# A change to a kernel

A Trainium2 kernel in raw Bass. Each change is traced through the code before it is run; then its result is given, and at the end why.

## The inputs

From the reference program:

~~~python
kernel_name = 'mk_vit_tower_postln_d2_tok_img1024_r4_d89858'
~~~

The reference program's inputs, by name, type and shape:

~~~text
x: float32 [16, 96, 96, 3]
L0_tok_W_proj: float32 [256, 768]
L0_tok_b_proj: float32 [256]
L0_tok_pos_emb: float32 [36, 256]
L0_attn_Wk: float32 [256, 256]
L0_attn_Wq: float32 [256, 256]
L0_attn_Wv: float32 [256, 256]
L0_attn_Wu: float32 [256, 256]
L0_attn_kln_w: float32 [16]
L0_attn_kln_b: float32 [16]
L0_attn_qln_w: float32 [16]
L0_attn_qln_b: float32 [16]
L0_ffn_cn_w1: float32 [256, 256]
L0_ffn_cn_b1: float32 [256]
L0_ffn_cn_w2: float32 [256, 128]
L0_ffn_cn_b2: float32 [128]
L0_ffn_cn_w3: float32 [128, 64]
L0_ffn_cn_b3: float32 [64]
L0_ffn_cn_w4: float32 [64, 1]
L0_ffn_cn_b4: float32 [1]
L0_ffn_gc_w1: float32 [256, 128]
L0_ffn_gc_b1: float32 [128]
L0_ffn_gc_w2: float32 [128, 64]
L0_ffn_gc_b2: float32 [64]
L0_ffn_gc_w3: float32 [64, 1]
L0_ffn_gc_b3: float32 [1]
L0_ffn_adaptive_range: float32 [1]
L1_attn_Wq: float32 [256, 256]
L1_attn_bq: float32 [256]
L1_attn_Wk: float32 [256, 256]
L1_attn_bk: float32 [256]
L1_attn_Wv: float32 [256, 256]
L1_attn_bv: float32 [256]
L1_attn_Wo: float32 [256, 256]
L1_attn_bo: float32 [256]
L1_ffn_Wr: float32 [256, 64]
L1_ffn_br: float32 [64]
L1_ffn_Wup: float32 [64, 256, 64]
L1_ffn_bup: float32 [64, 64]
L1_ffn_Wgate: float32 [64, 256, 64]
L1_ffn_bgate: float32 [64, 64]
L1_ffn_Wdown: float32 [64, 64, 256]
L1_ffn_bdown: float32 [64, 256]
~~~

## The kernel

This version passes the check below. Parts that the changes do not touch are left out, as marked.

~~~python
from contextlib import ExitStack
import numpy as np
import concourse.bass as bass
from concourse import mybir
F32 = mybir.dt.float32
F32R = mybir.dt.float32r
ALU = mybir.AluOpType
ACT = mybir.ActivationFunctionType
AX = mybir.AxisListType
P = 128
B, SEQ, E = 16, 36, 256
NT = B * SEQ
HALF = NT // 2
EC = E // P
KD = 768 // P
HEADS, HD = 16, 16
HPC = P // HD
QP = 64
PAIRS = B // 2
TRI = 3
NTRI = 6
TT, TTN = 96, 6
NX, XH = 64, 64
XP = NX // 2
GROUP = 64
NG = NT // GROUP
NGH = (NG + 1) // 2
BUDGET = NG * 16
EPS = 1e-5
NEG = -1e30
CYCLES = 3
WU = 2 * XP
WS = 4
HS = 4
HEAD = 1
LAG = 2
AHEAD = 3
TURN = {"scores": 9, "shift": 43, "sums": 48, "groups": 50, "selected": 70, "counts": 78, "total": 101}
FB = 6
CST = {}
def _constants():
    parts = []
    at = 0
    def put(name, a):
        nonlocal at
        full = np.zeros((P, a.shape[1]), np.float32)
        full[:a.shape[0]] = a
        CST[name] = (at, a.shape[1])
        parts.append(full)
        at += a.shape[1]
    p = np.arange(P)
    same_head = (p[:, None] // HD == p[None, :] // HD).astype(np.float32)
    put("ident", np.eye(P, dtype=np.float32))
    put("center", np.eye(P, dtype=np.float32) - same_head / HD)
    put("head_mean", same_head / HD)
    put("all_mean", np.full((P, P), 1.0 / E, np.float32))
    put("ones", np.ones((P, P), np.float32))
    put("same_half", (p[:, None] // NX == p[None, :] // NX).astype(np.float32))
    put("same_expert", (p[:, None] % NX == p[None, :] % NX).astype(np.float32))
    put("to_both", (p[:, None] == p[None, :] % NX).astype(np.float32))
    put("to_second", ((p[:, None] + NX) == p[None, :]).astype(np.float32))
    h = np.arange(E) // HD
    put("v_mask", (h[None, :] % TRI == (np.arange(TRI * SEQ) // SEQ)[:, None]).astype(np.float32))
    q = p % QP
    causal = np.where((np.arange(SEQ)[None, :] > q[:, None]) & (q[:, None] < SEQ), NEG, 0.0)
    put("causal", causal.astype(np.float32))
    put("head_of", (p[:, None] // HD == np.arange(HPC)[None, :]).astype(np.float32))
    put("sign", np.where(p < 64, 1.0, -1.0).astype(np.float32)[:, None])
    put("minus_sign", np.where(p < 64, -1.0, 1.0).astype(np.float32)[:, None])
    put("eps", np.full((P, 1), EPS, np.float32))
    half = HD // 2
    inv = (np.float32(1.0) / np.float32(10000.0) ** (np.arange(0, HD, 2, dtype=np.float32) / np.float32(HD))).astype(np.float32)
    ang = (np.arange(SEQ, dtype=np.float32)[None, :] * inv[:, None]).astype(np.float32)
    put("cos", np.cos(ang)[p % half])
    put("sin", np.sin(ang)[p % half] * np.where(p % HD < half, -1.0, 1.0)[:, None].astype(np.float32))
    put("before", (np.arange(NX)[None, :] < (p % NX)[:, None]).astype(np.float32))
    return np.concatenate(parts, axis=1)
CONST = _constants()
PAR = ["kln_w", "kln_b", "qln_w", "qln_b", "b_proj", "b_proj1", "cn_b1", "cn_b11", "cn_b2", "cn_b3", "cn_b4",
       "gc_b1", "gc_b2", "gc_b3", "ar", "bq", "bq1", "bk", "bk1", "bv", "bv1", "bo", "bo1"]
PCOL = {n: i for i, n in enumerate(PAR)}
NPAR = len(PAR)
SHUFFLE = [p - 8 if p % 16 >= 8 else p + 8 for p in range(32)]
def build(nc, d, out):
    ctx = ExitStack()
    with ctx:
        def sb(name, shape, dt=F32):
            return ctx.enter_context(nc.sbuf_tensor(name, shape, dt))
        def sem(name):
            return ctx.enter_context(nc.semaphore(name))
        ps = ctx.enter_context(nc.psum_tensor("ps", [P, 8, 512], F32))
        big_at = -(-nc.sbuf_base // 32) * 32
        big = sb("big", [P, EC * HPC * NT])
        tmp = sb("tmp", [P, 4224])
        cst = sb("cst", [P, CONST.shape[1]])
        par = sb("par", [P, NPAR])
        posb = sb("posb", [P, EC, SEQ])
        into = sb("into", [P, 4 * EC * E + WU * E])
        wa0 = into[:, 0:4 * EC * E].rearrange("p (m c n) -> p m c n", m=4, c=EC)
        wa1 = wa0
        w_in = into[:, 4 * EC * E:].rearrange("p (u c n) -> p u c n", c=EC, n=P)
        hh = into[:, 0:XP * NT].rearrange("p (x n) -> p x n", n=NT)
        cw = sb("cw", [P, 2 * E + 2 * P + 64 + P])
        gw = sb("gw", [P, 2 * P + 64 + P])
        wr = sb("wr", [P, EC, NX])
        br = sb("br", [TT, NX])
        bdown = sb("bdown", [P, E])
        bup = sb("bup", [P, XP])
        bgate = sb("bgate", [P, XP])
        wdown = sb("wdown", [P, XP, E])
        ha = sb("ha", [P, EC, NT])
        hb = sb("hb", [P, EC, NT])
        res = sb("res", [P, EC, NT])
        xc = sb("xc", [P, EC, NT])
        qt = sb("qt", [P, EC, NT + QP])
        kc = res
        def part(area, at, *shape, rows=P):
            n = int(np.prod(shape))
            flat = area[0:rows, at:at + n]
            if len(shape) == 1:
                return flat
            axes = "abcd"[:len(shape)]
            return flat.rearrange(f"p ({' '.join(axes)}) -> p {' '.join(axes)}",
                                  **{x: k for x, k in zip(axes[1:], shape[1:])})
        patches = part(big, 0, KD, NT)
        w_proj = part(big, KD * NT, KD, E)
        wkc = part(big, KD * (NT + E), 2, EC, E)
        kb = part(big, 0, EC, HPC, NT)
        sq = part(tmp, 0, EC, NT)
        sd = part(tmp, EC * NT, EC, NT)
        rs = part(tmp, 2 * EC * NT, EC, NT)
        scal = sb("scal", [P, 2, HPC])
        xr = sb("xr", [P, 2, EC, TRI * SEQ])
        vm = part(tmp, 0, 2, 2, E, rows=TRI * SEQ)
        ssb = part(tmp, 1024, 2, HEADS, SEQ)
        pt = part(tmp, 2176, 2, NTRI, P, rows=TRI * SEQ)
        osb = part(tmp, 3712, 2, E)
        psb = sb("psb", [P, 2, NTRI * TRI, SEQ])
        mx = sb("mx", [P, 2, HEADS])
        sm = sb("sm", [P, 2, HEADS])
        rc = sb("rc", [P, 2, HEADS])
        cx = sb("cx", [P, EC, NT])
        g1 = part(big, 0, EC, NT)
        g2 = part(big, 2 * NT, NT)
        g3 = part(big, 3 * NT, NT, rows=64)
        th = part(big, 4 * NT, NT)
        co = part(big, 5 * NT, NT)
        gsum = sb("gsum", [P, EC, B])
        gg1 = sb("gg1", [P, B])
        gg2 = sb("gg2", [64, B])
        gth = sb("gth", [P, B])
        gco = sb("gco", [P, 2])
        cg = sb("cg", [P, B])
        nk = NG - 1
        lg = part(tmp, 0, TTN, NX, rows=TT)
        sc = part(tmp, 384, TTN // 2, 2, NX, rows=TT)
        se = part(tmp, 768, HALF)
        wk = part(tmp, 1056, HALF)
        srt = part(tmp, 1344, HALF)
        alt = part(tmp, 3648, HALF)
        junk = part(tmp, 1632, NT)
        junk2 = part(tmp, 2208, NT)
        cum = part(tmp, 1632, 2, HALF)
        ine = part(tmp, 2208, 2, HALF)
        mask = part(tmp, 2784, HALF)
        msc = part(tmp, 3072, HALF)
        rden = part(tmp, 3360, HALF)
        ma = cx[0:NX, 0, :]
        mb = cx[0:NX, 1, :]
        dg = kc[0:NX, 0, :].rearrange("p (g e) -> p g e", e=NX)
        mask2 = kc[:, 1, 0:HALF]
        eq = part(big, 0, nk, HALF)
        gt = part(big, nk * HALF, nk, HALF)
        lm = sb("lm", [TT, TTN])
        ls = sb("ls", [TT, TTN])
        lr = sb("lr", [TT, TTN])
        st = sb("st", [NX, 2 * NG])
        st2 = sb("st2", [P, 2 * NG])
        st3 = sb("st3", [P, NGH])
        rank = sb("rank", [P, 2 * NGH])
        sel = sb("sel", [P, NG])
        sel2 = sb("sel2", [P, NG])
        dsel = sb("dsel", [P, NG])
        cnt = sb("cnt", [P, 2 * nk])
        base = sb("base", [P, nk])
        fs_dram = nc.dram_tensor("fs_dram", (NX, NT), F32, kind="Internal").ap()
        fb = part(tmp, 0, FB, NT)
        fst = sb("fst", [P, HALF])
        uu = qt[:].rearrange("p c n -> p (c n)")[:, 0:2 * NT].rearrange("p (s n) -> p s n", s=2)
        vv = hb
        hw = [xc[:, 0], xc[:, 1], part(tmp, FB * NT, NT)]
        h_parts = nc.alloc_sbuf_tensor_at("h_parts", [P, HS, 2, NT], F32R, offset=big_at)
        before = xc[:].rearrange("p c n -> p (c n)")[:, 0:2 * NT - NX]
        parts = nc.alloc_sbuf_tensor_at("parts", [P, 2 * EC * NT + WS * 2 * E], F32R, offset=big_at + 4 * 2 * nk * HALF)
        x_hi = parts[:, 0:EC * NT].rearrange("p (c n) -> p c n", c=EC)
        x_lo = parts[:, EC * NT:2 * EC * NT].rearrange("p (c n) -> p c n", c=EC)
        w_parts = parts[:, 2 * EC * NT:].rearrange("p (s part n) -> p s part n", s=WS, part=2)
        ofin = part(big, 0, TTN, E, rows=TT)
        bn = sb("bn", [TT, TTN, 6])
        ag = sb("ag", [TT, TTN, 2])
        sdf = sb("sdf", [TT, TTN])
        rsf = sb("rsf", [TT, TTN])
        def C(name, rows=P):
            a, n = CST[name]
            return cst[0:rows, a:a + n]
        def par_col(name, rows=P):
            return par[0:rows, PCOL[name]:PCOL[name] + 1]
        ident = C("ident")
        s_ld_cst = sem("s_ld_cst")
        s_ld_par = sem("s_ld_par")
        s_ld_pos = sem("s_ld_pos")
        s_ld_a0k = sem("s_ld_a0k")
        s_ld_a0v = sem("s_ld_a0v")
        s_ld_cn = sem("s_ld_cn")
        s_ld_gc = sem("s_ld_gc")
        s_ld_a1 = sem("s_ld_a1")
        s_ld_wr = sem("s_ld_wr")
        s_ld_misc = sem("s_ld_misc")
        s_ld_in = sem("s_ld_in")
        s_ld_down = sem("s_ld_down")
        s_w_psum = sem("s_w_psum")
        s_w_ready = sem("s_w_ready")
        s_tok_psum = sem("s_tok_psum")
        s_h0_ready = sem("s_h0_ready")
        s_kraw = sem("s_kraw")
        s_qraw = sem("s_qraw")
        s_kcopy = sem("s_kcopy")
        s_sq_k = sem("s_sq_k")
        s_sq_q = sem("s_sq_q")
        s_kvar = sem("s_kvar")
        s_qvar = sem("s_qvar")
        s_sd_k = sem("s_sd_k")
        s_sd_q = sem("s_sd_q")
        s_qk_ready = sem("s_qk_ready")
        s_xr_ready = sem("s_xr_ready")
        s_fs_stored = sem("s_fs_stored")
        s_s_psum = sem("s_s_psum")
        s_s_read = sem("s_s_read")
        s_sub_ready = sem("s_sub_ready")
        s_p_ready = sem("s_p_ready")
        s_v_psum = sem("s_v_psum")
        s_vm_ready = sem("s_vm_ready")
        s_turn_psum = sem("s_turn_psum")
        s_turned = sem("s_turned")
        s_o_psum = sem("s_o_psum")
        s_o_ready = sem("s_o_ready")
        s_rs_done = sem("s_rs_done")
        s_u_psum = sem("s_u_psum")
        s_r_ready = sem("s_r_ready")
        s_mean_psum = sem("s_mean_psum")
        s_xc_ready = sem("s_xc_ready")
        s_sqn_ready = sem("s_sqn_ready")
        s_var_psum = sem("s_var_psum")
        s_sdn_ready = sem("s_sdn_ready")
        s_x_ready = sem("s_x_ready")
        s_pool_ready = sem("s_pool_ready")
        s_gsum_ready = sem("s_gsum_ready")
        s_g1p = sem("s_g1p")
        s_g1r = sem("s_g1r")
        s_g2p = sem("s_g2p")
        s_g2r = sem("s_g2r")
# ... lines 262 to 275 left out
        s_lg_exp = sem("s_lg_exp")
        s_sc_ready = sem("s_sc_ready")
        s_tr_psum = sem("s_tr_psum")
        s_se_ready = sem("s_se_ready")
        s_srt_ready = sem("s_srt_ready")
        s_sh_psum = sem("s_sh_psum")
        s_m_ready = sem("s_m_ready")
        s_st_ready = sem("s_st_ready")
        s_st_psum = sem("s_st_psum")
        s_dg_ready = sem("s_dg_ready")
        s_g_psum = sem("s_g_psum")
        s_d_ready = sem("s_d_ready")
        s_rank_ready = sem("s_rank_ready")
        s_d_psum = sem("s_d_psum")
        s_cnt_ready = sem("s_cnt_ready")
        s_cnt_psum = sem("s_cnt_psum")
        s_mk_ready = sem("s_mk_ready")
        s_sum_psum = sem("s_sum_psum")
        s_fs_ready = sem("s_fs_ready")
        s_ug_psum = sem("s_ug_psum")
        s_ug_ready = sem("s_ug_ready")
        s_hh_ready = sem("s_hh_ready")
        s_xhi_ready = sem("s_xhi_ready")
        s_xlo_ready = sem("s_xlo_ready")
        s_whi_ready = sem("s_whi_ready")
        s_wlo_ready = sem("s_wlo_ready")
        s_hw_ready = sem("s_hw_ready")
        s_hhi_ready = sem("s_hhi_ready")
        s_hlo_ready = sem("s_hlo_ready")
        s_y_psum = sem("s_y_psum")
        s_y_ready = sem("s_y_ready")
        s_ag_ready = sem("s_ag_ready")
        s_yt_psum = sem("s_yt_psum")
        s_out_ready = sem("s_out_ready")
        s_stored = sem("s_stored")
        s_dve_n = sem("s_dve_n")
        s_act_n = sem("s_act_n")
        s_pool_n = sem("s_pool_n")
        s_ld_x = [sem(f"s_ld_x{i}") for i in range(3)]
        s_fb_ld = [sem(f"s_fb_ld{i}") for i in range(FB)]
        block = ctx.enter_context(nc.Block())
        def hs_(half):
            return slice(half * HALF, (half + 1) * HALF)
        def split(ap):
            return ap.rearrange("p (b t) -> p b t", t=SEQ)
        @block.sync
        def _(sp):
            sp.dma_start(cst[:], d["cst"]).then_inc(s_ld_cst, 16)
            sp.dma_start(par[:], d["par"]).then_inc(s_ld_par, 16)
            sp.dma_start(wa0[:, 0:2], d["wa0"][:, 0:2]).then_inc(s_ld_a0k, 16)
            for i in range(3):
                sp.dma_start(w_proj[:, 2 * i:2 * i + 2], d["w_proj"][:, 2 * i:2 * i + 2]).then_inc(s_ld_x[i], 16)
                sp.dma_start(patches[:, 2 * i:2 * i + 2], d["patches"][:, 2 * i:2 * i + 2]).then_inc(s_ld_x[i], 16)
            sp.dma_start(posb[:], d["pos"]).then_inc(s_ld_pos, 16)
            sp.dma_start(wa0[:, 2:4], d["wa0"][:, 2:4]).then_inc(s_ld_a0v, 16)
            sp.dma_start(cw[:], d["cw"]).then_inc(s_ld_cn, 16)
            sp.dma_start(gw[:], d["gw"]).then_inc(s_ld_gc, 16)
            sp.dma_start(wr[:], d["wr"]).then_inc(s_ld_wr, 16)
            sp.dma_start(br[:], d["br"]).then_inc(s_ld_wr, 16)
            sp.dma_start(bdown[:], d["bdown"]).then_inc(s_ld_misc, 16)
            sp.dma_start(bup[:], d["bup"]).then_inc(s_ld_misc, 16)
            sp.dma_start(bgate[:], d["bgate"]).then_inc(s_ld_misc, 16)
            sp.dma_start(into[:, 4 * EC * E:], d["w_in"]).then_inc(s_ld_in, 16)
            sp.dma_start(wdown[:], d["wdown"]).then_inc(s_ld_down, 16)
            sp.wait_ge(s_u_psum, 1)
            sp.dma_start(wa1[:], d["wa1"]).then_inc(s_ld_a1, 16)
            sp.wait_ge(s_fs_ready, 1)
            for half in range(2):
                sp.dma_start(fs_dram[:, hs_(half)], fst[NX * half:NX * half + NX, :]).then_inc(s_fs_stored, 16)
            sp.wait_ge(s_fs_stored, 32)
            for p in range(XP):
                if p >= FB:
                    sp.wait_ge(s_hw_ready, p - FB + 1)
                for j in range(2):
                    sp.dma_start(fb[XH * j:XH * j + XH, p % FB, :],
                                 fs_dram[2 * p + j:2 * p + j + 1, :].to_broadcast([XH, NT])).then_inc(s_fb_ld[p % FB], 16)
            for i in range(TTN):
                sp.wait_ge(s_out_ready, i + 1)
                sp.dma_start(out[i * TT:(i + 1) * TT, :], ofin[:, i, :]).then_inc(s_stored, 16)
            sp.wait_ge(s_stored, 16 * TTN)
        cw1 = cw[:, 0:2 * E].rearrange("p (c n) -> p c n", c=EC)
        cw2 = cw[:, 2 * E:2 * E + 2 * P].rearrange("p (c n) -> p c n", c=EC)
        cw3 = cw[:, 2 * E + 2 * P:2 * E + 2 * P + 64]
        cw4 = cw[0:64, 2 * E + 2 * P + 64:2 * E + 2 * P + 64 + P]
        gw1 = gw[:, 0:2 * P].rearrange("p (c n) -> p c n", c=EC)
        gw2 = gw[:, 2 * P:2 * P + 64]
        gw3 = gw[0:64, 2 * P + 64:2 * P + 64 + P]
        def layer_in(layer):
            return ha if layer == 0 else hb
        def pass_io(cy):
            return [(hb, res), (res, xc), (xc, res)][cy]
        @block.tensor
        def _(pe):
            def proj(w, x, bank, half_first=True):
                for half in range(2):
                    for c in range(EC):
                        for k in range(EC):
                            ins = pe.matmul(ps[:, bank + 2 * c + half, 0:HALF], w[:, k, c * P:(c + 1) * P],
                                            x[:, k, hs_(half)], start=(k == 0), stop=(k == EC - 1))
                return ins
            pe.wait_ge(s_ld_cst, 16)
            pe.wait_ge(s_ld_a0k, 16)
            for m in range(2):
                for ci in range(EC):
                    for co_ in range(EC):
                        ins = pe.matmul(ps[:, 4 + m, ci * E + co_ * P:ci * E + co_ * P + P],
                                        wa0[:, m, co_, ci * P:(ci + 1) * P], C("center"), start=True, stop=True)
                ins.then_inc(s_w_psum, 1)
            for k in range(KD):
                if k % 2 == 0:
                    pe.wait_ge(s_ld_x[k // 2], 32)
                for half in range(2):
                    for c in range(EC):
                        ins = pe.matmul(ps[:, 2 * c + half, 0:HALF], w_proj[:, k, c * P:(c + 1) * P],
                                        patches[:, k, hs_(half)], start=(k == 0), stop=(k == KD - 1))
            ins.then_inc(s_tok_psum, 1)
            def norm_stats(n):
                for half in range(2):
                    pe.wait_ge(s_r_ready, 2 * n + half + 1)
                    for c in range(EC):
                        ins = pe.matmul(ps[:, 4 + half, 0:HALF], C("all_mean"), res[:, c, hs_(half)],
                                        start=(c == 0), stop=(c == EC - 1))
                    ins.then_inc(s_mean_psum, 1)
                for half in range(2):
                    pe.wait_ge(s_sqn_ready, 2 * n + half + 1)
                    for c in range(EC):
                        ins = pe.matmul(ps[:, 6 + half, 0:HALF], C("all_mean"), sq[:, c, hs_(half)],
                                        start=(c == 0), stop=(c == EC - 1))
                    ins.then_inc(s_var_psum, 1)
            def attention(layer):
                x = layer_in(layer)
                w = wa0 if layer == 0 else wa1
                if layer == 0:
                    pe.wait_ge(s_w_ready, 2)
                    pe.wait_ge(s_h0_ready, 4)
                    proj(wkc[:, 0], x, 0).then_inc(s_kraw, 1)
                    proj(wkc[:, 1], x, 4).then_inc(s_qraw, 1)
                    for m, (psum, squares) in enumerate(((s_kvar, s_sq_k), (s_qvar, s_sq_q))):
                        pe.wait_ge(squares, 1)
                        pe.wait_ge(s_kcopy, m + 1)
                        buf = sq if m == 0 else sd
                        for half in range(2):
                            for c in range(EC):
                                ins = pe.matmul(ps[:, 4 * m + 2 * c + half, 0:HALF], C("head_mean"),
                                                buf[:, c, hs_(half)], start=True, stop=True)
                        ins.then_inc(psum, 1)
# ... lines 422 to 426 left out
                pe.wait_ge(s_ld_a0v, 16)
                def scores(n, i):
                    if i >= 2:
                        pe.wait_ge(s_s_read if layer == 0 else s_sub_ready, n - 1)
                    for j in range(2):
                        b = 2 * i + j
                        for c in range(EC):
                            ins = pe.matmul(ps[QP * j:QP * j + QP, 2 * (i % 2) + c, 0:HPC * SEQ],
                                            qt[:, c, b * SEQ:b * SEQ + QP], kb[:, c, :, b * SEQ:(b + 1) * SEQ],
                                            start=True, stop=True)
                    ins.then_inc(s_s_psum, 1)
                def values(n, i):
                    if n:
                        pe.wait_ge(s_vm_ready, n)
                    for j in range(2):
                        pe.wait_ge(s_xr_ready, 2 * n + j + 1)
                        for k in range(EC):
                            ins = pe.matmul(ps[0:TRI * SEQ, 6, j * E:(j + 1) * E], xr[:, j, k, :], w[:, 2, k, :],
                                            start=(k == 0), stop=(k == EC - 1))
                    ins.then_inc(s_v_psum, 1)
# ... lines 447 to 460 left out
                def weigh(n):
                    pe.wait_ge(s_turned, n + layer + 1)
                    pe.wait_ge(s_vm_ready, n + 1)
                    if n:
                        pe.wait_ge(s_o_ready, n)
                    for j in range(2):
                        for t in range(NTRI):
                            a, b_ = TRI * HD * t, min(TRI * HD * (t + 1), E)
                            ins = pe.matmul(ps[QP * j:QP * j + QP, 7, a:b_], pt[:, n % 2, t, QP * j:QP * j + QP],
                                            vm[:, n % 2, j, a:b_], start=True, stop=True)
                    ins.then_inc(s_o_psum, 1)
                n0 = PAIRS * layer
                pe.wait_ge(s_qk_ready, layer + 1)
                for i in range(PAIRS + 2):
                    if i < PAIRS:
                        scores(n0 + i, i)
                    if i >= 1:
                        turn(i - 1)
# ... lines 479 to 528 left out
            def route(step):
                if step == "scores":
                    pe.wait_ge(s_sc_ready, 1)
                    for i in range(TTN // 2):
                        ins = pe.transpose(ps[:, 3, i * TT:(i + 1) * TT],
                                           sc[:, i, :, :].rearrange("p h e -> p (h e)"), ident[0:TT, 0:TT])
                    ins.then_inc(s_tr_psum, 1)
                elif step == "shift":
                    pe.wait_ge(s_srt_ready, 1)
                    pe.matmul(ps[0:NX, 2, 0:HALF], ident[:, NX:P], srt[:], start=True, stop=True).then_inc(s_sh_psum, 1)
                elif step == "sums":
                    pe.wait_ge(s_st_ready, 1)
                    pe.matmul(ps[:, 1, 0:2 * NG], both, st[:], start=True, stop=True).then_inc(s_st_psum, 1)
                elif step == "groups":
                    pe.wait_ge(s_dg_ready, 1)
                    for j, bank in enumerate((0, 2)):
                        pe.matmul(ps[:, bank, 0:HALF], C("ones", NX),
                                  dg[:].rearrange("p g e -> p (g e)")[:, hs_(j)], start=True, stop=True)\
                          .then_inc(s_g_psum, 1)
                elif step == "selected":
                    pe.wait_ge(s_d_ready, 2)
                    pe.matmul(ps[:, 1, 0:NG], C("same_expert"), sel[:], start=True, stop=True).then_inc(s_d_psum, 1)
                elif step == "counts":
                    pe.wait_ge(s_cnt_ready, nk)
                    pe.matmul(ps[:, 2, 0:nk], C("same_expert"), cnt[:, 0:nk], start=True, stop=False)
                    pe.matmul(ps[:, 2, 0:nk], C("to_second"), cnt[:, nk:2 * nk], start=False, stop=True)\
                      .then_inc(s_cnt_psum, 1)
                elif step == "total":
                    pe.wait_ge(s_mk_ready, 1)
                    pe.matmul(ps[:, 3, 0:HALF], C("same_half"), msc[:], start=True, stop=True).then_inc(s_sum_psum, 1)
# ... lines 559 to 567 left out
            for u in range(WU):
# ... lines 569 to 572 left out
                for half in range(2):
                    for step, at in TURN.items():
                        if at == 2 * u + half:
                            route(step)
# ... lines 577 to 582 left out
                ins.then_inc(s_ug_psum, 1)
            for step, at in TURN.items():
                if at >= 2 * WU:
                    route(step)
            pe.wait_ge(s_fs_ready, 1)
            for p in range(XP):
                pe.wait_ge(s_whi_ready, WU + p + 1)
                pe.wait_ge(s_wlo_ready, WU + p + 1)
# ... lines 591 to 614 left out
        def _(act):
# ... lines 616 to 622 left out
            def bank4(first, half=None):
                return ps[:, first:first + 4, 0:HALF].rearrange("p (c h) n -> p c h n", c=EC)
            def halves(x):
                return x[:, :, 0:NT].rearrange("p c (h n) -> p c h n", h=2)
            def norm(n):
                for half in range(2):
                    act.wait_ge(s_xc_ready, 2 * n + half + 1)
                    act.activation(sq[:, :, hs_(half)], xc[:, :, hs_(half)], ACT.Square).then_inc(s_sqn_ready, 1)
                for half in range(2):
                    act.wait_ge(s_var_psum, 2 * n + half + 1)
                    act.activation(sd[:, 0, hs_(half)], ps[:, 6 + half, 0:HALF], ACT.Sqrt, bias=C("eps"))\
                       .then_inc(s_sdn_ready, 1)
# ... lines 635 to 653 left out
                def exps(n):
                    act.wait_ge(s_sub_ready, n + 1)
                    if n >= 2:
                        act.wait_ge(s_turn_psum, n - 1 + layer)
                        act.wait_ge(s_rs_done, n - 1)
                    act.activation(psb[:, n % 2, 0:HEADS, :], ssb[:, n % 2], ACT.Exp, scale=0.25)\
                       .then_inc(s_p_ready, 1)
# ... lines 661 to 716 left out
            def split_weights(u):
                if u >= WS:
                    if u - WS < WU:
                        act.wait_ge(s_ug_psum, u - WS + 1)
                    else:
                        act.wait_ge(s_y_psum, u - WS - WU + 1)
                w_ = w_in[:, u].rearrange("p c n -> p (c n)") if u < WU else wdown[:, u - WU]
                act.activation(w_parts[:, u % WS, 0], w_, ACT.Copy).then_inc(s_whi_ready, 1)
# ... lines 725 to 732 left out
            def split_hidden(p):
                act.wait_ge(s_hw_ready, p + 1)
                if p >= HS:
                    act.wait_ge(s_y_psum, p - HS + 1)
                act.activation(h_parts[:, p % HS, 0], hw[p % 3], ACT.Copy).then_inc(s_hhi_ready, 1)
            for u in range(WU):
                split_weights(u + AHEAD)
# ... lines 740 to 750 left out
                else:
                    act.activation(vv[:, p % 2].rearrange("p (h n) -> p h n", h=2), ps[:, bank:bank + 2, 0:HALF],
                                   ACT.Identity, bias=bgate[:, p:p + 1]).then_inc(s_ug_ready, 1)
            for p in range(XP):
                if p >= HEAD:
                    split_hidden(p)
                if p + AHEAD < XP:
                    split_weights(WU + p + AHEAD)
            act.wait_ge(s_ag_ready, TTN)
            act.activation(sdf[:], ag[:, :, 1], ACT.Sqrt, bias=C("eps", TT)).then_inc(s_sdn_ready, 1)
        @block.gpsimd
        def _(pool):
            for j in range(2):
                pool.memset(psb[:, j, HEADS:NTRI * TRI, :], 0.0).then_inc(s_pool_n, 1)
            for layer in range(2):
# ... lines 766 to 770 left out
                for i in range(PAIRS):
                    if layer or i:
                        pool.wait_ge(s_v_psum, PAIRS * layer + i)
                    for j in range(2):
                        b = 2 * i + j
                        rep = x[:, :, b * SEQ:(b + 1) * SEQ].unsqueeze(2).to_broadcast([P, EC, TRI, SEQ])
                        pool.tensor_copy(xr[:, j].rearrange("p k (r t) -> p k r t", r=TRI), rep).then_inc(s_xr_ready, 1)
            pool.wait_ge(s_ld_cst, 16)
# ... lines 779 to 784 left out
                pool.tensor_copy(before[rows, at:at + NX], C("before")[rows, :]).then_inc(s_pool_n, 1)
                pool.memset(before[rows, at + NX:2 * NT - NX], 0.0).then_inc(s_pool_n, 1)
            pool.wait_ge(s_pool_n, 9)
            def split_weights(u):
                pool.wait_ge(s_whi_ready, u + 1)
                w_ = w_in[:, u].rearrange("p c n -> p (c n)") if u < WU else wdown[:, u - WU]
                pool.tensor_tensor(w_parts[:, u % WS, 1], w_, w_parts[:, u % WS, 0].bitcast(F32), ALU.subtract)\
                    .then_inc(s_wlo_ready, 1)
            for u in range(AHEAD):
                split_weights(u)
            for u in range(WU):
                split_weights(u + AHEAD)
                if u % 2:
                    p = u // 2
                    pool.wait_ge(s_ug_ready, u + 1)
                    pool.tensor_tensor(hh[:, p], uu[:, p % 2], vv[:, p % 2], ALU.mult).then_inc(s_hh_ready, 1)
            for p in range(XP - AHEAD):
                split_weights(WU + p + AHEAD)
        @block.vector
        def _(v):
            marked = [0]
            def mark(ins):
                marked[0] += 1
                return ins.then_inc(s_dve_n, 1)
            def chain(ins):
                mark(ins)
                v.wait_ge(s_dve_n, marked[0])
# ... lines 812 to 821 left out
            for c in range(EC):
                for half in range(2):
                    v.tensor_tensor(split(ha[:, c, hs_(half)]), split(ps[:, 2 * c + half, 0:HALF]),
                                    posb[:, c].unsqueeze(1).to_broadcast([P, B // 2, SEQ]), ALU.add)\
                     .then_inc(s_h0_ready, 1)
            def halves(x):
                return x[:, :, 0:NT].rearrange("p c (h n) -> p c h n", h=2)
            def norm(n, dst):
                for half in range(2):
                    v.wait_ge(s_mean_psum, 2 * n + half + 1)
                    v.wait_ge(s_r_ready, 2 * n + half + 1)
                    v.tensor_tensor(xc[:, :, hs_(half)], res[:, :, hs_(half)],
                                    ps[:, 4 + half, 0:HALF].unsqueeze(1).to_broadcast([P, EC, HALF]), ALU.subtract)\
                     .then_inc(s_xc_ready, 1)
                for half in range(2):
                    v.wait_ge(s_sdn_ready, 2 * n + half + 1)
                    chain(v.reciprocal(rs[:, 0, hs_(half)], sd[:, 0, hs_(half)]))
                    if half == 0:
                        v.wait_ge(s_xc_ready, 2 * n + 2)
                    v.tensor_tensor(dst[:, :, hs_(half)], xc[:, :, hs_(half)],
                                    rs[:, 0, hs_(half)].unsqueeze(1).to_broadcast([P, EC, HALF]), ALU.mult)\
                     .then_inc(s_x_ready, 1)
            def attention(layer):
# ... lines 845 to 871 left out
                else:
                    cosb = C("cos").unsqueeze(1).to_broadcast([P, EC * B, SEQ])
                    sinb = C("sin").unsqueeze(1).to_broadcast([P, EC * B, SEQ])
                    def blocks(x):
                        return x[:, :, 0:NT].rearrange("p c (b t) -> p (c b) t", t=SEQ) if x is not qt else None
# ... lines 877 to 892 left out
                def spread(a):
                    return a.unsqueeze(2).to_broadcast([P, HEADS, SEQ])
                def keep_values(n):
                    v.wait_ge(s_v_psum, n + 1)
                    if n >= 2:
                        v.wait_ge(s_o_psum, n - 1)
                    v.tensor_tensor(vm[:, n % 2], ps[0:TRI * SEQ, 6, :].rearrange("p (j e) -> p j e", j=2),
                                    C("v_mask", TRI * SEQ).unsqueeze(1).to_broadcast([TRI * SEQ, 2, E]), ALU.mult)\
                     .then_inc(s_vm_ready, 1)
                def shift(n, i):
                    a = n % 2
                    pss = ps[:, 2 * a:2 * a + 2, 0:HPC * SEQ].rearrange("p c (h t) -> p c h t", t=SEQ)
# ... lines 905 to 908 left out
                    if layer == 0:
                        causal = C("causal").unsqueeze(1).unsqueeze(1).to_broadcast([P, EC, HPC, SEQ])
                        v.tensor_tensor(sh, pss, causal, ALU.add).then_inc(s_s_read, 1)
                        v.wait_ge(s_s_read, n + 1)
                        chain(v.tensor_reduce(mx[:, a], ssb[:, a], AX.X, ALU.max))
                        v.tensor_tensor(ssb[:, a], ssb[:, a], spread(mx[:, a]), ALU.subtract).then_inc(s_sub_ready, 1)
                    else:
                        mv = mx[:, a].rearrange("p (c h) -> p c h", c=EC)
                        chain(v.tensor_reduce(mv, pss, AX.X, ALU.max))
                        v.tensor_tensor(sh, pss, mv.unsqueeze(3).to_broadcast([P, EC, HPC, SEQ]), ALU.subtract)\
                         .then_inc(s_sub_ready, 1)
                def sums(n):
                    a = n % 2
                    v.wait_ge(s_p_ready, n + 1)
                    v.tensor_reduce(sm[:, a], psb[:, a, 0:HEADS, :], AX.X, ALU.add).then_inc(s_rs_done, 1)
                    v.wait_ge(s_rs_done, n + 1)
                    chain(v.reciprocal(rc[:, a], sm[:, a]))
                def keep_weighed(n):
                    a = n % 2
                    v.wait_ge(s_o_psum, n + 1)
                    if n >= 2:
                        v.wait_ge(s_turn_psum, n + layer)
                    v.tensor_tensor(osb[:, a].rearrange("p (h d) -> p h d", d=HD),
                                    ps[:, 7, 0:E].rearrange("p (h d) -> p h d", d=HD),
                                    rc[:, a].unsqueeze(2).to_broadcast([P, HEADS, HD]), ALU.mult)\
                     .then_inc(s_o_ready, 1)
                for i in range(PAIRS + 1):
                    if i < PAIRS:
                        shift(n0 + i, i)
                    if i >= 1:
                        sums(n0 + i - 1)
                    if i < PAIRS:
                        keep_values(n0 + i)
# ... lines 942 to 965 left out
            for cy in range(CYCLES):
                xin, xout = pass_io(cy)
                for half in range(2):
# ... lines 969 to 971 left out
                    if cy > 0:
                        v.wait_ge(s_f_ready, u - 1)
                    cgb = cg[:, half * B // 2:(half + 1) * B // 2].unsqueeze(2).to_broadcast([P, B // 2, SEQ])
                    chain(v.scalar_tensor_tensor(split(co[:, t_]), split(th[:, t_]), scal[:, 0, 0:1], cgb,
                                                 ALU.mult, ALU.add))
# ... lines 977 to 991 left out
            chain(v.tensor_tensor(lg[:], ps[0:TT, 3, 0:TTN * NX].rearrange("p (i e) -> p i e", e=NX),
                                  br[:].unsqueeze(1).to_broadcast([TT, TTN, NX]), ALU.add))
            chain(v.tensor_reduce(lm[:], lg[:], AX.X, ALU.max))
            v.tensor_tensor(lg[:], lg[:], lm[:].unsqueeze(2).to_broadcast([TT, TTN, NX]), ALU.subtract)\
             .then_inc(s_lg_sub, 1)
            v.wait_ge(s_lg_exp, 1)
            chain(v.tensor_reduce(ls[:].rearrange("p (i h) -> p i h", h=2), sc[:], AX.X, ALU.add))
            chain(v.reciprocal(lr[:], ls[:]))
            flat = sc[:].rearrange("p i h e -> p (i h) e")
            v.tensor_tensor(flat, flat, lr[:].unsqueeze(2).to_broadcast([TT, TTN, NX]), ALU.mult)\
             .then_inc(s_sc_ready, 1)
            v.wait_ge(s_tr_psum, 1)
# ... lines 1004 to 1051 left out
                src, dst = dst, src
            blocks_ = src[:].rearrange("p (g n) -> p g n", n=GROUP)
            mark(v.tensor_reduce(st[:, 0:NG][:, ::-1], blocks_, AX.X, ALU.add))
            ins = v.tensor_reduce(st[:, NG:2 * NG][:, ::-1], blocks_, AX.X, ALU.min)
            ins.then_inc(s_st_ready, 1)
            v.wait_ge(s_dve_n, marked[0])
            v.tensor_tensor(dg[:], ident[0:NX, 0:NX].unsqueeze(1).to_broadcast([NX, NG, NX]),
                            st[:, 0:NG].unsqueeze(2).to_broadcast([NX, NG, NX]), ALU.mult).then_inc(s_dg_ready, 1)
            v.wait_ge(s_st_psum, 1)
            mark(v.tensor_copy(st2[:], ps[:, 1, 0:2 * NG]))
            mark(v.tensor_copy(st3[0:NX, :], ps[0:NX, 1, 0:NGH]))
            mark(v.tensor_copy(st3[NX:P, :], ps[NX:P, 1, NG - NGH:NG]))
            v.wait_ge(s_dve_n, marked[0])
            v.wait_ge(s_g_psum, 2)
            v.wait_ge(s_pool_n, 9)
            gall = ps[:, 0:3:2, 0:HALF]
            for g in range(NGH):
                v.tensor_scalar(junk[:].rearrange("p (j n) -> p j n", j=2), gall, st3[:, g:g + 1], None,
                                ALU.is_gt, ALU.add, accum_out=rank[:, g:g + 1]).then_inc(s_rank_ready, 1)
                at = NT - NX - NX * g
                earlier = before[:, at:at + NT].rearrange("p (j n) -> p j n", j=2)
                if g:
                    v.wait_ge(s_dve_n, marked[0])
                mark(v.scalar_tensor_tensor(junk2[:].rearrange("p (j n) -> p j n", j=2), gall, st3[:, g:g + 1], earlier,
                                            ALU.is_equal, ALU.mult, accum_out=rank[:, NGH + g:NGH + g + 1]))
                v.wait_ge(s_rank_ready, g + 1)
            v.wait_ge(s_dve_n, marked[0])
            chain(v.tensor_tensor(rank[:, 0:NGH], rank[:, 0:NGH], rank[:, NGH:2 * NGH], ALU.add))
            v.tensor_scalar(sel[0:NX, 0:NGH], rank[0:NX, 0:NGH], float(BUDGET), None, ALU.is_lt).then_inc(s_d_ready, 1)
            v.tensor_scalar(sel[NX:P, NGH:NG], rank[NX:P, 2 * NGH - NG:NGH], float(BUDGET), None, ALU.is_lt)\
             .then_inc(s_d_ready, 1)
            for k in range(nk):
                mark(v.tensor_scalar(gt[:, k], se[:], st2[:, NG + k:NG + k + 1], None, ALU.is_gt, ALU.add,
                                         accum_out=cnt[:, k:k + 1]))
                v.tensor_scalar(eq[:, k], se[:], st2[:, NG + k:NG + k + 1], None, ALU.is_equal, ALU.add,
                                accum_out=cnt[:, nk + k:nk + k + 1]).then_inc(s_cnt_ready, 1)
            v.wait_ge(s_d_psum, 1)
            mark(v.tensor_copy(sel2[:], ps[:, 1, 0:NG]))
            v.wait_ge(s_cnt_psum, 1)
            mark(v.tensor_copy(base[:], ps[:, 2, 0:nk]))
            v.wait_ge(s_dve_n, marked[0])
            mark(v.tensor_tensor(dsel[:, 0:nk], sel2[:, 0:nk], sel2[:, 1:NG], ALU.subtract))
            mark(v.tensor_scalar(mask[:], se[:], 0.0, sel2[:, nk:NG], ALU.mult, ALU.add))
            mark(v.tensor_scalar(mask2[:], se[:], 0.0, None, ALU.mult))
            v.wait_ge(s_dve_n, marked[0])
            for k in range(nk + 1):
                if k < nk:
                    v.wait_ge(s_dve_n, marked[0] - 1)
                    mark(v.tensor_tensor_scan(cum[:, k % 2], eq[:, k], C("ones")[:, 0:1].to_broadcast([P, HALF]),
                                              base[:, k:k + 1], ALU.add, ALU.mult))
                if k >= 1:
                    v.wait_ge(s_dve_n, marked[0] - (1 if k < nk else 0))
                    mark(v.scalar_tensor_tensor(mask2[:], ine[:, (k - 1) % 2], dsel[:, k - 1:k], mask2[:], ALU.mult, ALU.add))
                if k < nk:
                    v.wait_ge(s_dve_n, marked[0] - 1)
                    mark(v.scalar_tensor_tensor(mask[:], gt[:, k], dsel[:, k:k + 1], mask[:], ALU.mult, ALU.add))
                    v.wait_ge(s_dve_n, marked[0] - 1)
                    mark(v.scalar_tensor_tensor(ine[:, k % 2], cum[:, k % 2], float(GROUP * (k + 1)), eq[:, k],
                                                ALU.is_le, ALU.mult))
            v.wait_ge(s_dve_n, marked[0])
            chain(v.tensor_tensor(mask[:], mask[:], mask2[:], ALU.add))
            v.tensor_tensor(msc[:], mask[:], se[:], ALU.mult).then_inc(s_mk_ready, 1)
            v.wait_ge(s_sum_psum, 1)
            chain(v.tensor_scalar(rden[:], ps[:, 3, 0:HALF], 1e-6, None, ALU.add))
            chain(v.reciprocal(rden[:], rden[:]))
            v.wait_ge(s_mk_ready, 1)
            v.tensor_tensor(fst[:], msc[:], rden[:], ALU.mult).then_inc(s_fs_ready, 1)
            for p in range(XP + LAG):
                if p < XP:
                    v.wait_ge(s_hh_ready, p + 1)
                    v.wait_ge(s_fb_ld[p % FB], 32 * (p // FB + 1))
                    if p >= 3:
                        v.wait_ge(s_hlo_ready, p - 2)
                    v.tensor_tensor(hw[p % 3], hh[:, p], fb[:, p % FB], ALU.mult).then_inc(s_hw_ready, 1)
                if p >= LAG:
                    q = p - LAG
                    v.wait_ge(s_hhi_ready, q + 1)
                    v.tensor_tensor(h_parts[:, q % HS, 1], hw[q % 3], h_parts[:, q % HS, 0].bitcast(F32), ALU.subtract)\
                     .then_inc(s_hlo_ready, 1)
            v.wait_ge(s_y_psum, XP + 1)
            for c in range(EC):
                ins = v.tensor_tensor(res[:, c].rearrange("p (h n) -> p h n", h=2), ps[:, 2 * c:2 * c + 2, 0:HALF],
                                      ha[:, c].rearrange("p (h n) -> p h n", h=2), ALU.add)
            ins.then_inc(s_y_ready, 1)
            for i in range(TTN):
                v.wait_ge(s_yt_psum, i // 2 + 1)
                chain(v.bn_stats(bn[:, i], ps[0:TT, 4 + i // 2, (i % 2) * E:(i % 2 + 1) * E]))
                v.bn_aggr(ag[:, i], bn[:, i]).then_inc(s_ag_ready, 1)
            v.wait_ge(s_sdn_ready, 7)
            chain(v.reciprocal(rsf[:], sdf[:]))
            for i in range(TTN):
                v.tensor_scalar(ofin[:, i], ps[0:TT, 4 + i // 2, (i % 2) * E:(i % 2 + 1) * E], ag[:, i, 0:1],
                                rsf[:, i:i + 1], ALU.subtract, ALU.mult).then_inc(s_out_ready, 1)
def _layout(a):
    def chunks(w):
        return np.ascontiguousarray(w.reshape(-1, P, w.shape[1]).transpose(1, 0, 2))
    x = a["x"].reshape(B, 6, 16, 6, 16, 3).transpose(2, 4, 5, 0, 1, 3).reshape(768, NT)
    cols = {
        "kln_w": np.tile(a["L0_attn_kln_w"], HPC), "kln_b": np.tile(a["L0_attn_kln_b"], HPC),
        "qln_w": np.tile(a["L0_attn_qln_w"], HPC), "qln_b": np.tile(a["L0_attn_qln_b"], HPC),
        "b_proj": a["L0_tok_b_proj"], "cn_b1": a["L0_ffn_cn_b1"], "cn_b2": a["L0_ffn_cn_b2"],
        "cn_b3": a["L0_ffn_cn_b3"], "cn_b4": np.tile(a["L0_ffn_cn_b4"], P), "gc_b1": a["L0_ffn_gc_b1"],
        "gc_b2": a["L0_ffn_gc_b2"], "gc_b3": np.tile(a["L0_ffn_gc_b3"], P), "ar": np.tile(a["L0_ffn_adaptive_range"], P),
        "bq": a["L1_attn_bq"], "bk": a["L1_attn_bk"], "bv": a["L1_attn_bv"], "bo": a["L1_attn_bo"],
    }
    par = np.zeros((P, NPAR), np.float32)
    for name, v in cols.items():
        for c in range(-(-len(v) // P)):
            part = v[c * P:(c + 1) * P]
            par[:len(part), PCOL[name + ("1" if c else "")]] = part
    def top(w, rows=P):
        full = np.zeros((rows, w.shape[1]), np.float32)
        full[:w.shape[0]] = w
        return full
    cw = np.concatenate([chunks(a["L0_ffn_cn_w1"]).reshape(P, -1), chunks(a["L0_ffn_cn_w2"]).reshape(P, -1),
                         a["L0_ffn_cn_w3"], top(np.tile(a["L0_ffn_cn_w4"], (1, P)))], axis=1)
    gw = np.concatenate([chunks(a["L0_ffn_gc_w1"]).reshape(P, -1), a["L0_ffn_gc_w2"],
                         top(np.tile(a["L0_ffn_gc_w3"], (1, P)))], axis=1)
    def experts_in(w):
        return w.reshape(XP, 2, EC, P, XH).transpose(3, 0, 2, 1, 4).reshape(P, XP, E)
    return {
        "cst": CONST, "par": par, "patches": chunks(x), "w_proj": chunks(a["L0_tok_W_proj"].T),
        "pos": chunks(a["L0_tok_pos_emb"].T),
        "wa0": np.stack([chunks(a["L0_attn_Wk"]), chunks(a["L0_attn_Wq"]), chunks(a["L0_attn_Wv"].T),
                         chunks(a["L0_attn_Wu"].T)], axis=1),
        "wa1": np.stack([chunks(a["L1_attn_" + n]) for n in ("Wq", "Wk", "Wv", "Wo")], axis=1),
        "cw": cw, "gw": gw, "wr": chunks(a["L1_ffn_Wr"]), "br": np.tile(a["L1_ffn_br"][None, :], (TT, 1)),
        "bdown": np.tile(a["L1_ffn_bdown"], (2, 1)), "bup": a["L1_ffn_bup"].reshape(XP, P).T,
        "bgate": a["L1_ffn_bgate"].reshape(XP, P).T,
        "w_in": np.stack([experts_in(a["L1_ffn_Wup"]), experts_in(a["L1_ffn_Wgate"])], axis=2).reshape(P, WU * E),
        "wdown": a["L1_ffn_Wdown"].reshape(XP, P, E).transpose(1, 0, 2),
    }
def kernel(**inputs):
    import concourse.bacc as _bacc
    from concourse.bass_utils import run_bass_kernel_spmd as _run
    arrays = {k: np.ascontiguousarray(v) for k, v in _layout({k: np.asarray(v) for k, v in inputs.items()}).items()}
    nc = _bacc.Bacc("TRN2", target_bir_lowering=False, num_devices=1)
    d = {k: nc.dram_tensor(k + "_in", v.shape, F32, kind="ExternalInput").ap() for k, v in arrays.items()}
    out = nc.dram_tensor("out", (NT, E), F32, kind="ExternalOutput").ap()
    build(nc, d, out)
    r = _run(nc, [{k + "_in": v for k, v in arrays.items()}], core_ids=[0])
    return r.results[0]["out"].reshape(B, SEQ, E)
~~~

## The check

Each version is built for the chip and then run in the instruction-level simulator with its race detector on. The run must end, and the outputs must be finite and agree with the reference within bounds. A version can fail by a data race, a semaphore race, a deadlock, NaN or inf, wrong values, a read of memory that it has not written, or a refusal by the build. The simulator fills memory that was never written with NaN and refuses most reads of bytes that still belong to an earlier tile.

## Change 1, to the kernel above

~~~diff
--- before.py
+++ after.py
@@ -35,8 +35,9 @@
 HEAD = 1
 LAG = 2
 AHEAD = 3
-TURN = {"scores": 9, "shift": 43, "sums": 48, "groups": 50, "selected": 70, "counts": 78, "total": 101}
-FB = 6
+TURN = {"scores": 10, "shift": 45, "sums": 48, "groups": 50, "selected": 70, "counts": 78, "total": 101}
+FB = 3
+FP = 2
 CST = {}
 def _constants():
     parts = []
@@ -184,11 +185,11 @@
         cnt = sb("cnt", [P, 2 * nk])
         base = sb("base", [P, nk])
         fs_dram = nc.dram_tensor("fs_dram", (NX, NT), F32, kind="Internal").ap()
-        fb = part(tmp, 0, FB, NT)
+        fb = part(tmp, 0, FB, FP, NT)
         fst = sb("fst", [P, HALF])
         uu = qt[:].rearrange("p c n -> p (c n)")[:, 0:2 * NT].rearrange("p (s n) -> p s n", s=2)
         vv = hb
-        hw = [xc[:, 0], xc[:, 1], part(tmp, FB * NT, NT)]
+        hw = [xc[:, 0], xc[:, 1], part(tmp, FB * FP * NT, NT)]
         h_parts = nc.alloc_sbuf_tensor_at("h_parts", [P, HS, 2, NT], F32R, offset=big_at)
         before = xc[:].rearrange("p c n -> p (c n)")[:, 0:2 * NT - NX]
         parts = nc.alloc_sbuf_tensor_at("parts", [P, 2 * EC * NT + WS * 2 * E], F32R, offset=big_at + 4 * 2 * nk * HALF)
@@ -343,12 +344,14 @@
             for half in range(2):
                 sp.dma_start(fs_dram[:, hs_(half)], fst[NX * half:NX * half + NX, :]).then_inc(s_fs_stored, 16)
             sp.wait_ge(s_fs_stored, 32)
-            for p in range(XP):
-                if p >= FB:
-                    sp.wait_ge(s_hw_ready, p - FB + 1)
+            fs_rows = fs_dram.rearrange("(p j) n -> j p n", j=2)
+            for f in range(XP // FP):
+                if f >= FB:
+                    sp.wait_ge(s_hw_ready, FP * (f - FB + 1))
                 for j in range(2):
-                    sp.dma_start(fb[XH * j:XH * j + XH, p % FB, :],
-                                 fs_dram[2 * p + j:2 * p + j + 1, :].to_broadcast([XH, NT])).then_inc(s_fb_ld[p % FB], 16)
+                    sp.dma_start(fb[XH * j:XH * j + XH, f % FB],
+                                 fs_rows[j:j + 1, FP * f:FP * f + FP, :].to_broadcast([XH, FP, NT]))\
+                      .then_inc(s_fb_ld[f % FB], 16)
             for i in range(TTN):
                 sp.wait_ge(s_out_ready, i + 1)
                 sp.dma_start(out[i * TT:(i + 1) * TT, :], ofin[:, i, :]).then_inc(s_stored, 16)
@@ -1119,10 +1122,10 @@
             for p in range(XP + LAG):
                 if p < XP:
                     v.wait_ge(s_hh_ready, p + 1)
-                    v.wait_ge(s_fb_ld[p % FB], 32 * (p // FB + 1))
+                    v.wait_ge(s_fb_ld[p // FP % FB], 32 * (p // FP // FB + 1))
                     if p >= 3:
                         v.wait_ge(s_hlo_ready, p - 2)
-                    v.tensor_tensor(hw[p % 3], hh[:, p], fb[:, p % FB], ALU.mult).then_inc(s_hw_ready, 1)
+                    v.tensor_tensor(hw[p % 3], hh[:, p], fb[:, p // FP % FB, p % FP], ALU.mult).then_inc(s_hw_ready, 1)
                 if p >= LAG:
                     q = p - LAG
                     v.wait_ge(s_hhi_ready, q + 1)
~~~

### Trace

1. The diff, in order.
 - `TURN`: "scores" moves from 9 to 10 and "shift" from 43 to 45. Touches bank 3 (transposes) and bank 2 (shift matmul), with `s_sc_ready`, `s_tr_psum`, `s_srt_ready`, `s_sh_psum`.
 - `FB` goes from 6 to 3, and `FP = 2` is new. `s_fb_ld` now has three semaphores.
 - `fb` becomes `part(tmp, 0, FB, FP, NT)`, and `hw[2]` starts at `FB * FP * NT`.
 - SP loads two rows of `fs_dram` per DMA through `fs_rows`, with a new `s_hw_ready` wait.
 - DVE waits on `s_fb_ld[p // FP % FB]` and reads `fb[:, p // FP % FB, p % FP]`.

2. Place of "scores". `if at == 2 * u + half` gave u=4, half 1 for 9 and gives u=5, half 0 for 10. The step waits `s_sc_ready` and writes bank 3. Could the later place close a cycle? Behind PE are now all of u=4's matmuls and its `s_ug_psum`, so consumers of units 0 to 4 can go on. `s_sc_ready` comes from DVE after `s_lg_exp`, an increment whose issuing line is not printed. DVE waits `s_tr_psum` next, and PE reaches that increment before it needs `s_srt_ready`. For weights, PE at u=5 needs unit 5 split: ACT issues it as `split_weights(u + AHEAD)` at u=2, where `u >= WS` asks `s_ug_psum` of 5-4+1 = 2, posted long before. The printed lines hold no cycle.

3. Place of "shift". 43 was u=21, half 1; 45 is u=22, half 1. The order in PE's stream is still scores 10, shift 45, sums 48, groups 50, selected 70, counts 78, total 101. Each of these waits on a DVE result that follows the former step: `s_st_ready` needs the sorting that uses the shift, and shift is still before sums (u=24, half 0). Unit 22 needs unit 22 split, issued at ACT u=19 and gated by `s_ug_psum` 19, which PE has posted by then. No reversal results.

4. Banks at the new places. Shift writes `ps[0:NX, 2, 0:HALF]`; groups writes bank 2 again only after `s_dg_ready`, which DVE posts after its merge. Scores writes bank 3 after `s_sc_ready`; the logits in bank 3 were read into `lg` by a chained DVE add before that. Could the route now land inside an up/gate accumulation in one of these banks? The gate evacuation reads `ps[:, bank:bank + 2, 0:HALF]`, but the value of `bank` is in left-out lines. The parity of `at` alters only which half follows, not the set of banks. Routing results stay in banks 1, 2, 3 and 0 across many units (for example groups at 50 to the rank loop), so unit results sharing those banks would destroy them whatever the place. The exact assignment remains unseen, as do any ACT waits in lines 740 to 750.

5. Shape and space of `fb`. 3*2*576 = 3456 columns, the same as 6*576. `part` with three axes yields `p (a b c) -> p a b c` with b=2, c=576, so `fb` is [128, 3, 2, 576]. `hw[2]` is at 3456 to 4032, inside 4224. No space grows.

6. Old tenants of `tmp`. Slot 2, position 1 covers 2880 to 3456: part of `mask`, all of `msc`, and part of `rden` (3360 to 3648). The first loads could overwrite these too early? SP waits `s_fs_ready` 1, posted by the tensor_tensor that reads `msc` and `rden`, then `s_fs_stored` 32. PE's read of `msc` ended before `s_sum_psum`, which DVE waited on before computing `rden`. `se`, at the bottom of the area, was last read for `msc`, and `s_mk_ready` was awaited before `fst`. Closed by `sp.wait_ge(s_fs_ready, 1)`. DVE's `hw[2]` write at p=2 likewise comes after its wait on `s_fb_ld`, which follows that store.

7. Which rows arrive. `rearrange("(p j) n -> j p n", j=2)` makes [2, 32, 576] with element row 2p+j. For f=0, j=0 the slice `fs_rows[0:1, 0:2, :]` names rows 0 and 2; j=1 names 1 and 3. The old code loaded `2 * p + j`, so p=0 wants 0, 1 and p=1 wants 2, 3: equal. For f=15, p is 30 and 31, rows 60 and 62 for j=0, 61 and 63 for j=1, the last row of 64. The slice [1, 2, 576] is broadcast to [64, 2, 576], and `fb[64j:64j+64, f % 3]` is [64, 2, 576]. Elements of each destination are named once; a repeated source is allowed by the Trainium skill's DMA page. The last dimension is contiguous and partitions are only in dim 0. DRAM order: the store's full 32 is awaited before the reads.

8. Semaphore counts for loads. Each f gives two DMAs of 16 to `s_fb_ld[f % 3]`. p=0 and 1: slot 0, wait 32. p=6: f=3, slot 0, wait 64. p=17: f=8, slot 2, 32*3 = 96; slot 2 has f=2, 5, 8, which is 96. p=31: f=15, slot 0, 32*6 = 192; loads 0, 3, 6, 9, 12, 15 give 192. Each awaited value needs both full increments.

9. Can early increments of a later load fill an earlier wait? The Trainium skill warns that two DMAs in flight on one semaphore can do this. The two sharing here, j=0 and j=1, are awaited only by their sum. Next-round loads on slot 0 begin at f=3 after `s_hw_ready` >= 2*(3-3+1) = 2. That is posted by DVE's multiplies for p=0 and p=1, both after their waits of 32. For p=1 the repeated wait is also before its increment. Slot 0 at f=15: `2 * (15 - 3 + 1)` = 26, so p=24 and 25, which are f=12, are finished. This closes the slot reuse as well, since `s_hw_ready` fires on the completion of the reads.

10. Deadlock in the ring. SP issues f=0, 1, 2 freely, feeding p=0 to 5. f=3 needs two multiplies, f=4 four, f=5 six, while p=6 needs only f=3. Three multiplies need no `s_hlo_ready`; p=3 needs 1, posted in DVE's own trip p=2 (q=0) after `s_hhi_ready`. ACT's hidden split wants `s_hw_ready` p+1, then from p=4 `s_y_psum`, independent of SP. The final trips p=32, 33 only finish q=30, 31.

11. The new DVE read. `fb[:, p // FP % FB, p % FP]` is [128, 576] at column 576*(2*(f%3) + p%2). At p=5 that is 2880, written by f=2's second row, rows 10 and 11. All operands stay SBUF float32 starting at partition 0, matching `hh[:, p]`.

12. Weighing. The riskiest new access is the reload of an `fb` slot over rows being read; `sp.wait_ge(s_hw_ready, FP * (f - FB + 1))` closes it. The moved routes keep their order and their data waits; a remaining doubt lies in unprinted ACT and PE lines around the units. The forecast is that this version should pass.

Verdict before the run: it passes the check (chance of passing: 88 in 100).

### Result

The version passed the check.

## Why change 1 passed

A near version was refused by the build:

~~~text
AssertionError: Cannot rearrange SBTensorHandle or PSumTensorHandle across different partitions
  line 1191, in kernel: build(nc, d, out)
  line 321, in build: @block.sync
  line 349, in _: sp.dma_start(fb[:, p % FB, :].rearrange("(j h) n -> j h n", j=2),
~~~

From that version to this one (the hunks that bear on the fault; 2 others are left out):

~~~diff
--- before.py
+++ after.py
@@ -344,10 +345,12 @@
                 sp.dma_start(fs_dram[:, hs_(half)], fst[NX * half:NX * half + NX, :]).then_inc(s_fs_stored, 16)
             sp.wait_ge(s_fs_stored, 32)
-            for p in range(XP):
-                if p >= FB:
-                    sp.wait_ge(s_hw_ready, p - FB + 1)
-                sp.dma_start(fb[:, p % FB, :].rearrange("(j h) n -> j h n", j=2),
-                             fs_dram[2 * p:2 * p + 2, :].unsqueeze(1).to_broadcast([2, XH, NT]))\
-                  .then_inc(s_fb_ld[p % FB], 16)
+            fs_rows = fs_dram.rearrange("(p j) n -> j p n", j=2)
+            for f in range(XP // FP):
+                if f >= FB:
+                    sp.wait_ge(s_hw_ready, FP * (f - FB + 1))
+                for j in range(2):
+                    sp.dma_start(fb[XH * j:XH * j + XH, f % FB],
+                                 fs_rows[j:j + 1, FP * f:FP * f + FP, :].to_broadcast([XH, FP, NT]))\
+                      .then_inc(s_fb_ld[f % FB], 16)
             for i in range(TTN):
                 sp.wait_ge(s_out_ready, i + 1)
@@ -1120,8 +1123,8 @@
                 if p < XP:
                     v.wait_ge(s_hh_ready, p + 1)
-                    v.wait_ge(s_fb_ld[p % FB], 16 * (p // FB + 1))
+                    v.wait_ge(s_fb_ld[p // FP % FB], 32 * (p // FP // FB + 1))
                     if p >= 3:
                         v.wait_ge(s_hlo_ready, p - 2)
-                    v.tensor_tensor(hw[p % 3], hh[:, p], fb[:, p % FB], ALU.mult).then_inc(s_hw_ready, 1)
+                    v.tensor_tensor(hw[p % 3], hh[:, p], fb[:, p // FP % FB, p % FP], ALU.mult).then_inc(s_hw_ready, 1)
                 if p >= LAG:
                     q = p - LAG
~~~

The load into `fb` is where it could most easily break: each pair needs two DRAM rows, one spread over each 64-partition half. The near version tried one DMA, `fb[:, p % FB, :].rearrange("(j h) n -> j h n", j=2)`. That splits the partition axis of an SBUF tensor, and the message refuses it: "Cannot rearrange SBTensorHandle or PSumTensorHandle across different partitions".

This version slices partitions instead, `fb[XH * j:XH * j + XH, f % FB]`, one DMA per `j`, so partitions stay in dim 0. Its only new rearrange of a tensor by rows, `fs_dram.rearrange("(p j) n -> j p n", j=2)`, is on DRAM. The earlier passing kernel was protected by the same half slices.

Two DMAs now fill a slot, so the wait goes from `16 * (p // FB + 1)` to `32 * (p // FP // FB + 1)`. Slot reuse is held by `sp.wait_ge(s_hw_ready, FP * (f - FB + 1))`.

The deciding rule is in the message. The Trainium skill's DMA page agrees that partitions come from dim 0, but says an SBUF-side pattern stepping partitions in a later dim builds and mis-addresses; here the builder refused it first. On a chip: not run.

The trace in hindsight. The forecast was right. Step 7 decided it: "partitions are only in dim 0", with rows 0 and 2 for j=0 and 1 and 3 for j=1; steps 8 and 9 recount correctly (32, 64, 96, 192; reuse at 2 and 26).

Step 10 is false in "independent of SP": `s_hw_ready` follows DVE's wait on `s_fb_ld`, which SP's loads raise. No cycle follows, since load f waits only for multiplies fed by loads up to f-3.

Step 3 is false in "Each of these waits on a DVE result that follows the former step": DVE posts `s_dg_ready` before it waits on `s_st_psum`, and `s_cnt_ready` before it waits on `s_d_psum`, so "groups" and "counts" do not depend on the step before them. The order of the steps is unchanged, so no reversal follows.

Steps 2, 3 and 4 rest partly on left-out lines; step 4 leaves the value of `bank` open. The pass settles for the simulator that the moves to 10 and 45 neither deadlock nor collide there.

To carry over. When a change merges or reshapes DMAs into an SBUF tile, check that the SBUF side reaches partitions by slicing dim 0, with any row regrouping on the DRAM side, and recount the semaphore total per slot.
